# A change to a kernel

A Trainium2 kernel in raw Bass. Each change is traced through the code before it is run; then its result is given, and at the end why.

## The kernel

This version passes the check below. Parts that the changes do not touch are left out, as marked.

~~~python
import concourse.bass as bass
from concourse import mybir
F32, BF16 = mybir.dt.float32, mybir.dt.bfloat16
I32, U32 = mybir.dt.int32, mybir.dt.uint32
ALU, ACT, AX = mybir.AluOpType, mybir.ActivationFunctionType, mybir.AxisListType
P = 128
BIG = 1.0e30
EPS = 1.0e-5
NEG_SLOPE = 0.2
def note(nc, what): pass
def ceil_div(a, b):
    return -(-a // b)
class Engine:
    def __init__(self, nc, raw, name):
        self.raw, self.sem, self.count, self.waited = raw, nc.alloc_semaphore(name), 0, {}
    def done(self, instruction):
        self.count += 1
        instruction.then_inc(self.sem, 1)
        return (self.sem, self.count)
    def need(self, *marks):
        for mark in marks:
            if mark is None:
                continue
            if isinstance(mark, list):
                self.need(*mark)
                continue
            sem, value = mark
            if self.waited.get(sem.name, 0) < value:
                self.raw.wait_ge(sem, value)
                self.waited[sem.name] = value
        return self.raw
class Landing:
    def __init__(self, nc, name, n=1):
        self.sems, self.counts = [nc.alloc_semaphore(f"{name}{i}") for i in range(n)], [0] * n
    def sent(self, instruction, slot=0):
        self.counts[slot] += 16
        instruction.then_inc(self.sems[slot], 16)
        return (self.sems[slot], self.counts[slot])
    def all(self):
        return [(s, c) for s, c in zip(self.sems, self.counts) if c]
class Arena:
    def __init__(self, nc, nbytes):
        self.words = nbytes // 4
        self.whole = nc.alloc_sbuf_tensor("arena", [P, self.words], F32)
        self.used = 0
    def take(self, *dims, dtype=F32):
        n = 1
        for d in dims:
            n *= d
        size = 2 if dtype == BF16 else 4
        words = ceil_div(n * size, 4)
        words += words % 2
        assert self.used + words <= self.words, (self.used, words, self.words)
        view = self.whole[:, self.used:self.used + words]
        self.used += words
        if dtype != F32:
            view = view.bitcast(dtype)
        view = view[:, 0:n]
        if len(dims) == 2:
            return view.rearrange("p (a b) -> p a b", a=dims[0])
        if len(dims) == 3:
            return view.rearrange("p (a b c) -> p a b c", a=dims[0], b=dims[1])
        return view
def spread(ap, axis, n):
    v = ap.unsqueeze(axis)
    shape = list(v.shape)
    shape[axis] = n
    return v.to_broadcast(shape)
def build(nc, t, out):
    N, D = t["x"].shape
    E = t["src"].shape[0]
    H, HD = t["L0_gnn_al1"].shape
    NT, ET = ceil_div(N, P), ceil_div(E, P)
    NI = ET + NT - 1
    NIC = ceil_div(NI, P)
    LAST = N - (NT - 1) * P
    K = D // P
# ... lines 78 to 83 stand in the diff
    L = Engine(nc, nc.gpsimd, "gpsimd_done")
    Q = Engine(nc, nc.sync, "sync_done")
    def dram(name, shape, dtype=F32):
        return nc.dram_tensor(name, shape, dtype, kind="Internal").ap()
    def sbuf(name, shape, dtype=F32):
        return nc.alloc_sbuf_tensor(name, shape, dtype)[tuple(slice(None) for _ in shape)]
    bank = [nc.alloc_psum_tensor(f"bank{i}", [P, 512], F32)[:, :] for i in range(8)]
    bank_free = [None] * 8
    x = sbuf("x_nodes", [P, NT, D])
    ident = sbuf("ident", [P, P])
    iota = sbuf("iota_free", [P, P])
    ones = sbuf("ones", [P, P])
    ones16 = sbuf("ones16", [P, P], BF16)
    tri16 = sbuf("tri16", [P, P], BF16)
    iota_item = sbuf("iota_item", [P, 4])
    valid_row = sbuf("valid_row", [P, 1])
    stats = sbuf("ln_stats", [P, NT, 6])
# ... lines 101 to 108 stand in the diff
    edge_value = sbuf("edge_value", [P, N_COL])
# ... lines 110 to 117 stand in the diff
    x_dma = Landing(nc, "x_landed")
    m_ident0 = L.done(L.raw.memset(ident, 0.0))
    m_ones = L.done(L.raw.memset(ones, 1.0))
    m_ident = L.done(L.need(m_ident0).affine_select(
        out=ident, in_=ident, compare_op=ALU.not_equal, fill=1.0, base=0, pattern=[[-1, P]],
# ... lines 123 to 131 left out
    m_x0 = V.done(V.raw.memset(x[:, NT - 1, :], 0.0))
    half = (NT - 1) // 2
    for a, b in ((0, half), (half, NT - 1)):
        m_x = x_dma.sent(Q.raw.dma_start(
            x[:, a:b, :], t["x"][a * P:b * P, :].rearrange("(t p) d -> p t d", p=P)))
    m_x = x_dma.sent(Q.need(m_x0).dma_start(x[0:LAST, NT - 1, :], t["x"][(NT - 1) * P:N, :]))
    note(nc, "items")
# ... lines 139 to 145 stand in the diff
             V.done(V.raw.memset(pad_key, -5.0))]
    A = S
    n_pad = ET * P - E
    for rows, whole, pad in ((src_rows, t["src"], pad_node), (dst_rows, t["dst"], pad_far)):
        index_dma.sent(A.raw.dma_start(rows[0:E].rearrange("(a b) -> a b", a=16),
                                       whole.rearrange("(a b) -> a b", a=16)))
# ... lines 152 to 164 left out
    before = arena.take(NIC, ET)
# ... lines 166 to 173 left out
    bank_free[0] = m
# ... lines 175 to 180 left out
    with nc.allow_non_contiguous_dma(reason="one word per item"):
        m_it = index_dma.sent(Q.need(m_ni).dma_start(item_tile.rearrange("(c p) -> p c", p=P), node_tile_i))
        m_item_row = index_dma.sent(Q.need(m_it, m_rows).dma_start(item_tile_row, item_tile[0:NI].unsqueeze(0)))
    src_i = arena.take(NIC, P, dtype=U32)
    dst_i = arena.take(NIC, P, dtype=I32)
    gather_dma = Landing(nc, "item_rows_landed")
    for c in range(NIC):
        for rows, into in ((src_rows, src_i), (dst_rows, dst_i)):
            m_rows_in = gather_dma.sent(L.need(m_eu, m_rows, m_item_row).indirect_dma_start(
                out=into[:, c, :].bitcast(I32), out_offset=None, in_=rows.rearrange("(a b) -> a b", b=P),
                in_offset=bass.IndirectOffsetOnAxis(ap=edge_tile_u[:, c:c + 1], axis=0)))
# ... lines 192 to 200 left out
    m = V.done(V.need(m).scalar_tensor_tensor(inside, local, float(P), inside, ALU.is_lt, ALU.mult))
    m = V.done(V.need(m).scalar_tensor_tensor(dst_f, dst_f, 1.0, inside, ALU.add, ALU.mult))
    m_key = V.done(V.need(m).tensor_scalar(dst_f, dst_f, -1.0, None, ALU.add))
# ... lines 204 to 241 stand in the diff
    def ln_stats(m_in):
        for j in range(NT):
            m = V.done(V.need(m_in if not isinstance(m_in, dict) else m_in[j]).bn_stats(stats[:, j, :], x[:, j, :]))
# ... lines 245 to 253 left out
    class Buckets:
# ... lines 255 to 269 left out
        def scan(self):
            g, n, s, pre = self.groups, self.n, self.small, self.prefix
            m0 = V.done(V.raw.memset(pre[:, 0:1], 0.0))
            run = pre[:, 1:1 + g * n]
            m = V.done(V.need(self.m, m0).tensor_tensor_scan(run, run, run, 0.0, ALU.add, ALU.max))
            first = pre[:, 0:g * n].rearrange("p (b g) -> p b g", b=n)[:, :, 0]
            last = run.rearrange("p (b g) -> p b g", b=n)[:, :, g - 1]
            padded, self.end, shift, whole = s[:, 0, :], s[:, 1, :], s[:, 2, :], s[:, 3, :].bitcast(I32)
            m = V.done(V.need(m).tensor_tensor(padded, last, first, ALU.subtract))
            m = V.done(V.need(m).tensor_scalar(padded, padded, float(P - 1), None, ALU.add))
            m = V.done(V.need(m).tensor_copy(whole, padded))
            m = V.done(V.need(m).tensor_scalar(whole, whole, 7, 7, ALU.arith_shift_right, ALU.logical_shift_left))
            m = V.done(V.need(m).tensor_copy(padded, whole))
            m = V.done(V.need(m).tensor_tensor_scan(self.end, padded, padded, 0.0, ALU.add, ALU.max))
            m = V.done(V.need(m).tensor_tensor(shift, self.end, padded, ALU.subtract))
            m = V.done(V.need(m).tensor_tensor(shift, shift, first, ALU.subtract))
            base = pre[:, 0:g * n].rearrange("p (b g) -> p b g", b=n)
            self.m = V.done(V.need(m).tensor_tensor(base, base, spread(shift, 2, g), ALU.add))
# ... lines 288 to 300 left out
        def tile_row(self, n_tiles, compare, tiles_f, tiles_i, dram_row, row, landing):
            cols = ceil_div(n_tiles, P)
            m = V.done(V.need(m_iota).tensor_scalar(tiles_f, iota_item[:, 0:cols], float(P), None, ALU.mult))
            m = V.done(V.need(m, self.m).tensor_tensor(
                compare, spread(self.end, 1, cols), spread(tiles_f, 2, self.n), ALU.is_le))
            m = V.done(V.need(m).tensor_reduce(tiles_f, compare, AX.X, ALU.add))
            m = V.done(V.need(m).tensor_scalar(tiles_f, tiles_f, float(self.n - 1), None, ALU.min))
            m = V.done(V.need(m).tensor_copy(tiles_i, tiles_f))
            with nc.allow_non_contiguous_dma(reason="one word per tile"):
# ... lines 310 to 355 stand in the diff
    def gat(layer, W, al, ar, b, rows_of, before_slots, background):
        note(nc, f"gat{layer} feat")
        Q.need(before_slots)
# ... lines 359 to 369 left out
        def feat_transpose(j):
            rows, m_rows = rows_of(j)
            tb = bank[j % 2]
# ... lines 373 to 378 left out
        def feat_product(j):
            fb = bank[2 + j % 2]
            for k in range(K):
                m2 = T.done(T.need(m_rows_T[j], m_wext, bank_free[2 + j % 2]).matmul(
# ... lines 383 to 397 left out
            if j:
                m4 = feat_product(j - 1)
        m_er_nodes = m4
# ... lines 401 to 442 stand in the diff
                                 er_nodes.rearrange("p a b -> p (a b)")[:, bass.ds(r * H, H)],
# ... lines 444 to 571 stand in the diff
        V.need(m)
        marks = {}
        for j in range(NT):
            m = V.done(V.raw.tensor_tensor(hidden[:, j, :].rearrange("p (h d) -> p h d", h=H),
                                           acc[:, j, 0:D].rearrange("p (h d) -> p h d", h=H),
                                           spread(r_den[:, j, :], 2, HD), ALU.mult))
            m = V.done(V.need(m).tensor_tensor(hidden[:, j, :], hidden[:, j, :], bias, ALU.add))
            marks[j] = S.done(S.need(m).activation(hidden[:, j, :], hidden[:, j, :], ACT.Relu))
        return marks
    w_dma = [Landing(nc, f"w_items_landed{i}_") for i in range(ceil_div(NI, 64))]
    note(nc, "ln0")
    m_ln = ln_stats([m_x, m_x0])
# ... lines 584 to 604 stand in the diff
    sort_dma = Landing(nc, "sort_landed")
    buckets = Buckets(sort_member, N_COL, NT, sort_prefix, sort_work, sort_small, (0, 1))
    sort = {}
    def split(pos, pos_i, tile, row, m):
        m = V.done(V.need(m).tensor_copy(pos_i, pos))
        m = V.done(V.need(m).tensor_scalar(pos_i, pos_i, 7, None, ALU.arith_shift_right))
        m = V.done(V.need(m).tensor_copy(tile, pos_i))
        return V.done(V.need(m).scalar_tensor_tensor(row, tile, -float(P), pos, ALU.mult, ALU.add))
    def sort_begin():
# ... lines 614 to 620 stand in the diff
        m = V.done(V.need(m_in).tensor_scalar(sort_dst, sort_dst, 7, None, ALU.logical_shift_left))
        m2 = V.done(V.raw.tensor_scalar(sort_local, sort_src, P - 1, None, ALU.bitwise_and))
        m = V.done(V.need(m, m2).tensor_tensor(sort_local, sort_local, sort_dst, ALU.bitwise_or))
        m = V.done(V.need(m).tensor_copy(edge_value, sort_local))
        sort["value"] = V.done(V.need(m).tensor_scalar(edge_value, edge_value, 1.0, None, ALU.add))
# ... lines 626 to 634 left out
        sort["row"] = buckets.tile_row(NI, sort_cmp, sort_tiles_f, sort_tiles_i, sorted_tile, sorted_tile_row, sort_dma)
    sort_todo = [sort_begin]
    for a, b in buckets.chunks:
        sort_todo.append(lambda a=a, b=b: sort_members(a, b))
    for q in range(len(buckets.chunks)):
        sort_todo.append(lambda q=q: buckets.totals(q, sort["m"]))
    sort_todo.append(buckets.scan)
    for q in range(len(buckets.chunks)):
        sort_todo.append(lambda q=q: buckets.positions(q, sort_pos))
    sort_todo.append(sort_end)
    assert len(sort_todo) + 4 <= NG
# ... lines 646 to 656 stand in the diff
        if g == 0:
            sort["iota"] = L.done(L.need(h1[0]).iota(iota_tiles, [[1, NI]], base=0, channel_multiplier=0,
                                                     allow_small_or_imprecise_dtypes=True))
            return
        per = ceil_div(N_COL, NG - 4)
        for c in range((g - 1) * per, min(N_COL, g * per)):
            s = c % 8
            m1 = V.done(V.need(sort["m"], sort["iota"], sort.get(("inv", s))).tensor_scalar(
                to_row[:, s, :], iota, edge_to_row[:, c:c + 1], None, ALU.is_equal))
            m = V.done(V.raw.tensor_scalar(to_tile[:, s, :], iota_tiles, edge_to_tile[:, c:c + 1],
                                           edge_value[:, c:c + 1], ALU.is_equal, ALU.mult))
            sort[("inv", s)] = m = T.done(T.need(m, bank_free[INV]).matmul(
                bank[INV][:, 0:NI], to_row[:, s, :], to_tile[:, s, :], start=(c == 0), stop=(c == N_COL - 1)))
# ... lines 670 to 681 stand in the diff
    shared_dma = Landing(nc, "shared_weights_landed")
    wide2_dma = Landing(nc, "expert_weights2_landed")
    token_dma = Landing(nc, "token_rows_written", 4)
    tile_in_dma = Landing(nc, "expert_tile_in", 4)
    tile_out_dma = Landing(nc, "expert_tile_out", 2)
    pick_dma = Landing(nc, "expert_rows_picked", 4)
    misc_dma = Landing(nc, "tile_rows_moved")
    def experts(layer, m_x, n_exp, F, w1_dram, b1_dram, w2_dram, b2_dram, router, router_bias,
# ... lines 690 to 692 left out
        free = {}
        arena.used = base[0]
# ... lines 695 to 707 left out
        mask = arena.take(NT, n_exp + 1)
# ... lines 709 to 717 left out
        arena.used = w2_at
# ... lines 719 to 760 left out
        turned = {}
# ... lines 762 to 780 left out
        bank_free[lb] = m
# ... lines 782 to 828 left out
        m2 = V.done(V.raw.tensor_tensor(hit[:, 1, :, :], hit[:, 1, :, :], over(pair_w[:, 1, :]), ALU.mult))
# ... lines 830 to 838 left out
        m2 = V.done(V.need(m_valid, m).tensor_scalar(s4[:, 0:1], valid_row, -1.0, None, ALU.add))
# ... lines 840 to 845 left out
        m1 = V.done(V.raw.tensor_tensor(to_tile, spread(iota[:, 0:ntiles], 1, 2 * NT), spread(at_tile, 2, ntiles),
                                        ALU.is_equal))
# ... lines 848 to 853 left out
        mt = T.done(mt)
# ... lines 855 to 862 left out
        turned, masks = {}, {}
# ... lines 864 to 912 left out
        arena.used = work_at
# ... lines 914 to 995 left out
        arena.used = base[0]
# ... lines 997 to 1016 left out
        m_x[j] = m
# ... lines 1018 to 1022 left out
    arena.used = 0
# ... lines 1024 to 1071 left out
    lfree, turned = {}, {}
# ... lines 1073 to 1078 left out
        b_ = j % 2
# ... lines 1080 to 1082 left out
        turned[j] = bank_free[b_] = S.done(S.need(m, lfree.get(("n_T", b_))).activation(
            n_T[:, b_, :], bank[b_][:, 0:K * P], ACT.Copy))
    def add_product(j, which):
        b_ = j % 2
# ... lines 1087 to 1090 left out
        m_x[j] = bank_free[2 + b_] = V.done(V.need(m, m_x[j]).tensor_tensor(x[:, j, :], x[:, j, :], bank[2 + b_][:, 0:D], ALU.add))
# ... lines 1092 to 1104 left out
    m_acc = m_own
    for g in range(NG):
        n = min(G, NI - g * G)
        s0, half = (g % 4) * G, (g % 2) * G
# ... lines 1109 to 1113 left out
        m_oh = V.done(V.need(lfree.get(("hot", g % 2))).tensor_tensor(
            g_hot[:, half:half + n, :], spread(iota, 1, n),
            spread(s_loc[:, g * G:g * G + n], 2, P), ALU.is_equal))
# ... lines 1117 to 1156 left out
        b_ = j % 2
        mt = T.done(T.need(bank_free[b_]).transpose(bank[b_][0:E1, 0:P], mask[:, j, 0:E1], ident))
        mt = S.done(S.need(mt, efree.get(("mask_T", b_))).activation(mask_T[0:E1, b_, :], bank[b_][0:E1, 0:P], ACT.Copy))
        bank_free[b_] = mt
        mt = T.done(T.need(mt, bank_free[2 + b_]).matmul(bank[2 + b_][:, 0:D], mask_T[0:E1, b_, :], b2[0:E1, :],
                                                         start=True, stop=True))
# ... lines 1163 to 1181 left out
    arena.used = 0
# ... lines 1183 to 1212 left out
~~~

## The check

Each version is built for the chip and then run in the instruction-level simulator with its race detector on. The run must end, and the outputs must be finite and agree with the reference within bounds. A version can fail by a data race, a semaphore race, a deadlock, NaN or inf, wrong values, a read of memory that it has not written, or a refusal by the build. The simulator fills memory that was never written with NaN and refuses most reads of bytes that still belong to an earlier tile.

## Change 1, to the kernel above

~~~diff
--- before.py
+++ after.py
@@ -78,6 +78,11 @@
     ROW = D + H
     G = 4
     NG = ceil_div(NI, G)
+    CG = 4
+    CI = CG * G
+    NC = ceil_div(NI, CI)
+    LAG = 11
+    RING = 12
     V = Engine(nc, nc.vector, "vector_done")
     S = Engine(nc, nc.scalar, "scalar_done")
     T = Engine(nc, nc.tensor, "tensor_done")
@@ -101,8 +106,6 @@
     mean_var = sbuf("ln_mean_var", [P, NT, 2])
     rstd = sbuf("ln_rstd", [P, NT])
     item_tile_row = sbuf("item_tile_row", [1, NI], I32)
-    any_f_T = sbuf("any_fence_fwd", [H, P])
-    any_b_T = sbuf("any_fence_bwd", [H, P])
     N_COL = E // P + 1
     edge_to_tile = sbuf("edge_to_tile", [P, N_COL])
     edge_to_row = sbuf("edge_to_row", [P, N_COL])
@@ -110,8 +113,9 @@
     sorted_value = sbuf("sorted_value", [P, NI])
     arena = Arena(nc, 165 * 1024)
     item_local = arena.take(NIC * P)
-    lane_src = arena.take(NI, dtype=U32)
-    fence = arena.take(NI + 1)
+    item_src = arena.take(NIC * P, dtype=U32)
+    fence = arena.take(NC, CI + 3)
+    any_fence = arena.take(2, NC)
     gat_base = arena.used
     constants = Landing(nc, "constants_landed")
     index_dma = Landing(nc, "index_landed")
@@ -139,7 +143,6 @@
     pad_node, pad_far, pad_key = (arena.take(P, dtype=d)[0:1, :] for d in (I32, I32, F32))
     src_rows = dram("src_rows", (ET * P,), I32)
     dst_rows = dram("dst_rows", (ET * P,), I32)
-    src_stream = dram("src_stream", (NI * P,), U32)
     key_stream = dram("key_stream", (NI * P + 2,))
     item_tile = dram("item_tile", (NIC * P,), I32)
     m_pad = [V.done(V.raw.memset(pad_node, 0)), V.done(V.raw.memset(pad_far, 1 << 20)),
@@ -204,38 +207,42 @@
     stream_dma = Landing(nc, "stream_written")
     for c in range(NIC):
         n = min(P, NI - c * P)
-        m_st = stream_dma.sent(Q.need(m_rows_in).dma_start(
-            src_stream[c * P * P:(c * P + n) * P].rearrange("(a b) -> a b", b=P), src_i[0:n, c, :]))
         m_st = stream_dma.sent(Q.need(m_key).dma_start(
             key_stream[1 + c * P * P:1 + (c * P + n) * P].rearrange("(a b) -> a b", b=P), dst_f[0:n, c, :]))
     m_st = stream_dma.sent(Q.need(m_pad).dma_start(key_stream[0:1].unsqueeze(0), pad_key[:, 0:1]))
     m_st = stream_dma.sent(Q.raw.dma_start(key_stream[NI * P + 1:NI * P + 2].unsqueeze(0), pad_key[:, 1:2]))
-    keys = arena.take(NI + 2)
+    keys = arena.take(NC, CI + 2)
+    m_keys0 = V.done(V.raw.memset(keys, 0.0))
     lane_dma = Landing(nc, "lanes_landed")
-    lane_dma.sent(Q.need(m_st).dma_start(lane_src, src_stream.rearrange("(p c) -> p c", p=P)))
+    Q.need(m_st, m_keys0)
     with nc.allow_non_contiguous_dma(reason="the neighbours of each lane's ends"):
-        for at in (0, 1, 2):
-            view = key_stream[at:at + NI * P].rearrange("(p c) -> p c", p=P)
-            lo, hi = ((0, 1), (0, NI), (NI - 1, NI))[at]
-            m_lane = lane_dma.sent(Q.raw.dma_start(keys[:, at + lo:at + hi], view[:, lo:hi]))
-    m = V.done(V.need(m_lane).tensor_tensor(fence, keys[:, 1:NI + 2], keys[:, 0:NI + 1], ALU.not_equal))
-    m_fence = V.done(V.need(m).tensor_scalar(fence, fence, -BIG, None, ALU.mult))
-    any_f, any_b = arena.take(1), arena.take(1)
-    V.done(V.need(m_fence).tensor_reduce(any_f, fence[:, 0:NI], AX.X, ALU.min))
-    m = V.done(V.raw.tensor_reduce(any_b, fence[:, 1:NI + 1], AX.X, ALU.min))
-    rep = arena.take(2, H)
-    V.done(V.need(m).tensor_copy(rep[:, 0, :], any_f.to_broadcast([P, H])))
-    m = V.done(V.raw.tensor_copy(rep[:, 1, :], any_b.to_broadcast([P, H])))
-    T.need(m, m_ident).transpose(bank[1][0:H, 0:P], rep[:, 0, :], ident)
-    m = T.done(T.raw.transpose(bank[1][0:H, P:2 * P], rep[:, 1, :], ident))
-    V.done(V.need(m).tensor_copy(any_f_T, bank[1][0:H, 0:P]))
-    m_any = V.done(V.raw.tensor_copy(any_b_T, bank[1][0:H, P:2 * P]))
-    bank_free[1] = m_any
+        for k0, k1, n in ((0, NC - 1, CI), (NC - 1, NC, NI - (NC - 1) * CI)):
+            for at, lo, hi in ((0, 0, 1), (1, 0, n), (2, n - 1, n)):
+                first = at + k0 * CI * P
+                view = key_stream[first:first + (k1 - k0) * n * P].rearrange("(k p c) -> p k c", p=P, c=n)
+                m_lane = lane_dma.sent(Q.raw.dma_start(keys[:, k0:k1, at + lo:at + hi], view[:, :, lo:hi]))
+    m = V.done(V.raw.memset(fence, 1.0))
+    m = V.done(V.need(m_lane, m).tensor_tensor(fence[:, :, 1:CI + 2], keys[:, :, 1:CI + 2], keys[:, :, 0:CI + 1],
+                                               ALU.not_equal))
+    n_last = NI - (NC - 1) * CI
+    m = V.done(V.need(m).memset(fence[:, NC - 1, n_last + 2:n_last + 3], 1.0))
+    m = V.done(V.need(m).tensor_scalar(fence, fence, -BIG, None, ALU.mult))
+    m_fence = m
+    V.need(m_fence)
+    for k0, k1, n in ((0, NC - 1, CI), (NC - 1, NC, n_last)):
+        V.done(V.raw.tensor_reduce(any_fence[:, 0, k0:k1], fence[:, k0:k1, 1:n + 1], AX.X, ALU.min))
+        m_any = V.done(V.raw.tensor_reduce(any_fence[:, 1, k0:k1], fence[:, k0:k1, 2:n + 2], AX.X, ALU.min))
+    src_f = arena.take(NIC, P)
+    m = V.done(V.need(m_rows_in).tensor_copy(src_f, src_i))
+    for c in range(NIC):
+        mt = T.done(T.need(m, m_ident).transpose(bank[3][:, c * P:(c + 1) * P], src_f[:, c, :], ident))
+    m_src = V.done(V.need(mt).tensor_copy(item_src, bank[3][:, 0:NIC * P]))
+    bank_free[3] = m_src
     for c in range(NIC):
         mt = T.done(T.need(m_local, m_ident).transpose(bank[2][:, c * P:(c + 1) * P], local[:, c, :], ident))
     m_item_local = V.done(V.need(mt).tensor_copy(item_local, bank[2][:, 0:NIC * P]))
     bank_free[2] = m_item_local
-    m_items = [m_item_local, m_fence, m_any, m_lane, m_item_row]
+    m_items = [m_item_local, m_fence, m_any, m_src, m_item_row]
     E0, F0 = t["L0_ffn_b1p"].shape
     E1, F1 = t["L1_ffn_b1"].shape
     max_tiles = [(2 * N + e * (P - 1)) // P for e in (E0, E1)]
@@ -310,46 +317,55 @@
                 m = landing.sent(Q.need(m).dma_start(dram_row.rearrange("(c p) -> p c", p=P), tiles_i))
             return landing.sent(Q.need(m).dma_start(row, dram_row[0:n_tiles].unsqueeze(0)))
     arena.used = gat_base
-    spill = dram("spilled_features", (NI * P, D))
-    er_slots = dram("er_slots", (NI * P, H))
-    w_slots = dram("w_slots", (NI * P, H))
+    el_slots = dram("el_slots", (NC * CI * P, H))
+    top_slots = dram("top_slots", (NC * CI * P, H))
     tables = [dram(f"table{n}", (N, ROW)) for n in range(2)]
-    hidden = arena.take(NT, D)
     acc = arena.take(NT, ROW)
-    fwd = arena.take(H, NI)
-    top = arena.take(H, NI)
-    after_idle = arena.used
-    el = arena.take(H, NI)
-    er_lane = arena.take(NI, H)
-    per_item = arena.take(NI, H)
-    ring = arena.take(4 * G, ROW)
-    ring_b = ring.rearrange("p a b -> p (a b)")[:, 0:4 * G * D].rearrange("p (a b) -> p a b", b=D)
+    ring = arena.take(RING * G, ROW)
+    hidden = ring.rearrange("p a b -> p (a b)")[:, 0:NT * D].rearrange("p (a b) -> p a b", b=D)
     messages_at = arena.used
     messages = arena.take(2 * G, ROW)
+    one_hot = arena.take(2 * G, P)
+    one_hot_T = arena.take(2 * G, P)
+    sum_hot = arena.take(2 * G, P)
     after_messages, arena.used = arena.used, messages_at
     a_rows = arena.take(2, D)
     a_prod = arena.take(K, D)
     rows_in = arena.take(2, D)
     rows_T = arena.take(2, K * P)
+    feats = arena.take(3, ROW)
+    r_den = arena.take(NT, H)
     assert arena.used <= after_messages
     arena.used = after_messages
-    one_hot = arena.take(2 * G, P)
-    one_hot_T = arena.take(2 * G, P)
     w_ext = arena.take(K, D + 2 * H)
     bias = arena.take(D)
     er_nodes = arena.take(NT, H)
-    feats = arena.take(3, ROW)
-    r_den = arena.take(NT, H)
-    carry = arena.take(H)
+    er_item = arena.take(3 * CI, H)
+    w_item = arena.take(2 * CI, H)
+    top_item = arena.take(CI, H)
+    slot_in = arena.take(CI, H)
+    slot_out = arena.take(CI, H)
+    el_flat = arena.take(H * (CI + 2))
+    fwd_flat = arena.take(H * (CI + 2))
+    top_flat = arena.take(H * (CI + 2))
+    mask_f_flat = arena.take(H * (CI + 2))
+    mask_b_flat = arena.take(H * (CI + 2))
+    carry = arena.take(2 * H)
     carry_T = arena.take(P + 1)
-    carry_back = arena.take(H)
+    any_T = arena.take(P)
+    enter = arena.take(H)
+    past = arena.take(2)
+    seam = arena.take(6, H + 2)
+    match = arena.take(2)
+    factor = arena.take(H)
+    sort_space = arena.used
     table_dma = Landing(nc, "table_rows_written", 3)
     weight_dma = Landing(nc, "gat_weights_landed")
-    gathered = Landing(nc, "rows_gathered", 4)
-    spilled = Landing(nc, "rows_spilled", 4)
-    slot_dma = Landing(nc, "slots_moved")
-    back_dma = Landing(nc, "features_back", 4)
-    er_dma = Landing(nc, "er_slots_written")
+    gathered = Landing(nc, "rows_gathered", RING)
+    el_out_dma = Landing(nc, "el_slots_written", 2)
+    el_in_dma = Landing(nc, "el_lanes_landed")
+    top_out_dma = Landing(nc, "top_slots_written")
+    top_in_dma = Landing(nc, "top_items_landed")
     tile_regs_v = [nc.vector.alloc_register(f"node_tile_v{i}") for i in range(G)]
     tile_regs_t = [nc.tensor.alloc_register(f"node_tile_t{i}") for i in range(G)]
     free = {}
@@ -401,42 +417,43 @@
         m_table = table_dma.all()
         note(nc, f"gat{layer} A")
         L.need(m_table)
+        sum_banks = ((6, 7, 3), (6, 7, 0, 1))[layer]
+        m_acc0 = V.done(V.raw.memset(acc, 0.0))
+        acc_flat = acc.rearrange("p a b -> p (a b)")
+        by_head = lambda rows_: rows_.rearrange("p c h -> p h c")
+        heads = lambda flat, n: flat[:, 0:H * (n + 2)].rearrange("p (h c) -> p h c", h=H)
+        marks = {}
         def gather_group(g):
-            n = min(G, NI - g * G)
-            s0 = (g % 4) * G
+            n, s0 = min(G, NI - g * G), (g % RING) * G
             for k in range(n):
                 c = g * G + k
-                m_g = gathered.sent(L.need(m_items, free.get(("ring", g % 4))).indirect_dma_start(
+                m_g = gathered.sent(L.need(m_items, free.get(("ring", g % RING))).indirect_dma_start(
                     out=ring[:, s0 + k, :], out_offset=None, in_=tables[layer],
-                    in_offset=bass.IndirectOffsetOnAxis(ap=lane_src[:, c:c + 1], axis=0)), g % 4)
-            return m_g
-        def keep_group(g, m_g):
-            n, s0 = min(G, NI - g * G), (g % 4) * G
-            m_el = S.done(S.need(m_g).activation(el[:, :, g * G:g * G + n],
-                                                 ring[:, s0:s0 + n, D:ROW].rearrange("p c h -> p h c"), ACT.Copy))
-            m_sp = spilled.sent(Q.need(m_g).dma_start(
-                spill.rearrange("(p c) d -> p c d", p=P)[:, g * G:g * G + n, :], ring[:, s0:s0 + n, 0:D]), g % 4)
-            free[("ring", g % 4)] = [m_el, m_sp]
-            return m_el
+                    in_offset=bass.IndirectOffsetOnAxis(ap=item_src[:, c:c + 1], axis=0)), g % RING)
+            marks[("gathered", g)] = m_g
+        def el_out(g):
+            n, s0 = min(G, NI - g * G), (g % RING) * G
+            k = g // CG
+            marks[("el_out", k)] = el_out_dma.sent(Q.need(marks[("gathered", g)], marks.get(("el_in", k - 2))).dma_start(
+                el_slots[g * G * P:(g * G + n) * P, :].rearrange("(i p) h -> p i h", p=P),
+                ring[:, s0:s0 + n, D:ROW]), k % 2)
         def er_one_hot(g):
-            n, half, tb = min(G, NI - g * G), (g % 2) * G, bank[4 + g % 2]
+            n, half, tb = min(G, NI - g * G), (g % 2) * G, bank[4]
             m_oh = V.done(V.need(m_items, free.get(("one_hot", g % 2))).tensor_tensor(
                 one_hot[:, half:half + n, :], spread(iota, 1, n),
                 spread(item_local[:, g * G:g * G + n], 2, P), ALU.is_equal))
             for k in range(n):
-                m = T.done(T.need(m_oh, bank_free[4 + g % 2]).transpose(
+                m = T.done(T.need(m_oh, bank_free[4]).transpose(
                     tb[:, k * P:(k + 1) * P], one_hot[:, half + k, :], ident))
-            free[("one_hot", g % 2)] = marks[("transposed", g)] = m
-        def er_turn(g):
-            n, half, tb = min(G, NI - g * G), (g % 2) * G, bank[4 + g % 2]
-            m = S.done(S.need(marks[("transposed", g)], free.get(("one_hot_T", g % 2))).activation(
+            free[("one_hot", g % 2)] = m
+            m = S.done(S.need(m, free.get(("one_hot_T", g % 2))).activation(
                 one_hot_T[:, half:half + n, :], tb[:, 0:n * P].rearrange("p (a b) -> p a b", b=P), ACT.Copy))
-            bank_free[4 + g % 2] = marks[("turned", g)] = m
+            bank_free[4] = marks[("turned", g)] = m
         def er_product(g):
-            n, half, eb = min(G, NI - g * G), (g % 2) * G, bank[6 + g % 2]
+            n, half, eb = min(G, NI - g * G), (g % 2) * G, bank[5]
             T.need(m_er_nodes, m_item_row)
             T.raw.reg_load(tile_regs_t[0:n], item_tile_row[:, g * G:g * G + n])
-            T.need(marks[("turned", g)], bank_free[6 + g % 2])
+            T.need(marks[("turned", g)], bank_free[5])
             for k in range(n):
                 r = T.raw.snap(tile_regs_t[k], min_val=0, max_val=NT - 1)
                 m = T.raw.matmul(eb[:, k * H:(k + 1) * H], one_hot_T[:, half + k, :],
@@ -444,128 +461,194 @@
                                  start=True, stop=True)
             free[("one_hot_T", g % 2)] = marks[("er", g)] = T.done(m)
         def er_keep(g):
-            n, eb = min(G, NI - g * G), bank[6 + g % 2]
-            m_ei = V.done(V.need(marks[("er", g)]).tensor_copy(per_item[:, g * G:g * G + n, :],
-                                                             eb[:, 0:n * H].rearrange("p (a b) -> p a b", b=H)))
-            bank_free[6 + g % 2] = m_ei
-            if g % 16 == 15 or g == NG - 1:
-                a, b_ = (g // 16) * 16 * G, min(NI, g * G + G)
-                marks["er_written"] = er_dma.sent(Q.need(m_ei).dma_start(
-                    er_slots[a * P:b_ * P, :].rearrange("(i p) h -> p i h", p=P), per_item[:, a:b_, :]))
-        marks, m_gathered = {}, {}
-        for g in range(NG + 3):
-            if g < NG:
-                m_gathered[g] = gather_group(g)
-                er_one_hot(g)
-            if 1 <= g < NG + 1:
-                er_turn(g - 1)
-            if 2 <= g < NG + 2:
-                er_product(g - 2)
-                m_el = keep_group(g - 2, m_gathered[g - 2])
-            if g >= 3:
-                er_keep(g - 3)
-            if g < NG:
-                background(g)
-        m_es = marks["er_written"]
-        m_el_all, m_spilled = m_el, spilled.all()
-        m_er = slot_dma.sent(Q.need(m_es).dma_start(er_lane, er_slots.rearrange("(p c) h -> p c h", p=P)))
-        note(nc, f"gat{layer} max")
-        def scan(to, data, mask, start, backwards):
-            for h in range(H):
-                o, d, f = to[:, h, :], data[:, h, :], mask
-                if backwards:
-                    o, d, f = o[:, ::-1], d[:, ::-1], f[:, ::-1]
-                m = V.done(V.raw.tensor_tensor_scan(o, f, d, start if start.__class__ is float else start[:, h:h + 1],
-                                                    ALU.add, ALU.max))
-            return m
-        def carry_in(ends, any_T, backwards, m):
-            m = V.done(V.need(m).tensor_copy(carry, ends))
-            m = T.done(T.need(m, bank_free[0]).transpose(bank[0][0:H, 0:P], carry, ident))
-            m2 = V.done(V.raw.memset(carry_T[0:H, :], -BIG))
-            o, f, d = (carry_T[0:H, 0:P], any_T, bank[0][0:H, 0:P]) if backwards else (
-                carry_T[0:H, 1:P + 1], any_T, bank[0][0:H, 0:P])
+            n, at = min(G, NI - g * G), (g * G) % (3 * CI)
+            bank_free[5] = marks[("er_kept", g // CG)] = V.done(
+                V.need(marks[("er", g)], marks.get(("weights", g // CG - 3))).tensor_copy(
+                    er_item[:, at:at + n, :], bank[5][:, 0:n * H].rearrange("p (a b) -> p a b", b=H)))
+        def size(k):
+            return min(CI, NI - k * CI)
+        def el_in(k):
+            n = size(k)
+            marks[("el_in", k)] = el_in_dma.sent(Q.need(marks[("el_out", k)], marks.get(("el_turned", k - 1))).dma_start(
+                slot_in[:, 0:n, :], el_slots[k * CI * P:(k * CI + n) * P, :].rearrange("(p c) h -> p c h", p=P)))
+        def carries(k, ends, backwards, m):
+            d = 1 if backwards else 0
+            free["carry_copied"] = V.done(V.need(m, free.get("carry")).tensor_copy(carry[:, 0:H], ends))
+            m = V.done(V.raw.tensor_copy(carry[:, H:2 * H], any_fence[:, d, k:k + 1].to_broadcast([P, H])))
+            T.need(m, bank_free[2]).transpose(bank[2][0:H, 0:P], carry[:, 0:H], ident)
+            m = free["carry"] = T.done(T.raw.transpose(bank[2][0:H, P:2 * P], carry[:, H:2 * H], ident))
+            marks["turned_ends"] = [m, S.done(S.need(m, free.get("any_T")).activation(
+                any_T[0:H, :], bank[2][0:H, P:2 * P], ACT.Copy))]
+        def carries_in(k, backwards):
+            first = k == 0 or backwards
+            ends_T, any_ = bank[2][0:H, 0:P], any_T[0:H, :]
+            edge = P if backwards else 0
+            if first:
+                m = V.done(V.need(free.get("carry_T")).memset(carry_T[0:H, edge:edge + 1], -BIG))
+                start = -BIG
+            else:
+                m = V.done(V.need(free.get("carry_T"), marks["past"]).tensor_copy(carry_T[0:H, 0:1], past[0:H, 0:1]))
+                start = past[0:H, 0:1]
+            to = carry_T[0:H, 0:P] if backwards else carry_T[0:H, 1:P + 1]
             if backwards:
-                o, f, d = o[:, ::-1], f[:, ::-1], d[:, ::-1]
-            m = V.done(V.need(m, m2).tensor_tensor_scan(o, f, d, -BIG, ALU.add, ALU.max))
+                to, ends_T, any_ = to[:, ::-1], ends_T[:, ::-1], any_[:, ::-1]
+            m = free["any_T"] = V.done(V.need(m, marks["turned_ends"]).tensor_tensor_scan(
+                to, any_, ends_T, start, ALU.add, ALU.max))
+            if not backwards:
+                marks["past"] = V.done(V.need(m).tensor_copy(past[0:H, 0:1], carry_T[0:H, P:P + 1]))
             at = 1 if backwards else 0
-            m = T.done(T.need(m).transpose(bank[0][:, P:P + H], carry_T[0:H, at:at + P], ident[0:H, 0:H]))
-            m = V.done(V.need(m).tensor_copy(carry_back, bank[0][:, P:P + H]))
-            bank_free[0] = m
-            return m
-        V.need(m_el_all)
-        m = scan(fwd, el, fence[:, 0:NI], -BIG, False)
-        m = carry_in(fwd[:, :, NI - 1], any_f_T, False, m)
-        V.need(m)
-        m = scan(fwd, el, fence[:, 0:NI], carry_back, False)
-        V.need(m)
-        m = scan(top, fwd, fence[:, 1:NI + 1], -BIG, True)
-        m = carry_in(top[:, :, 0], any_b_T, True, m)
-        V.need(m)
-        m = scan(top, fwd, fence[:, 1:NI + 1], carry_back, True)
-        er_hc = er_lane.rearrange("p c h -> p h c")
-        V.done(V.need(m, m_er).tensor_tensor(el, el, er_hc, ALU.add))
-        m = V.done(V.raw.tensor_tensor(top, top, er_hc, ALU.add))
-        V.done(V.need(m).scalar_tensor_tensor(el, el, NEG_SLOPE, el, ALU.mult, ALU.max))
-        m = V.done(V.raw.scalar_tensor_tensor(top, top, NEG_SLOPE, top, ALU.mult, ALU.max))
-        m = V.done(V.need(m).tensor_tensor(el, el, top, ALU.subtract))
-        m = S.done(S.need(m).activation(er_lane.rearrange("p c h -> p h c"), el, ACT.Exp))
-        m = slot_dma.sent(Q.need(m).dma_start(w_slots.rearrange("(p c) h -> p c h", p=P), er_lane))
-        m_w_items, m_w_slots, CH = {}, [m, m_er], 64
-        def load_weights(i):
-            a, b_ = i * CH, min(NI, (i + 1) * CH)
-            m_w_items[i] = w_dma[i].sent(Q.need(m_w_slots).dma_start(
-                per_item[:, a:b_, :], w_slots[a * P:b_ * P, :].rearrange("(i p) h -> p i h", p=P)))
-        note(nc, f"gat{layer} B")
-        m_acc = V.done(V.raw.memset(acc, 0.0))
-        acc_flat = acc.rearrange("p a b -> p (a b)")
-        Q.need(m_spilled, m_el_all)
-        def load_features(g):
-            n, s0 = min(G, NI - g * G), (g % 4) * G
-            marks[("features", g)] = back_dma.sent(Q.need(free.get(("ring", g % 4))).dma_start(
-                ring_b[:, s0:s0 + n, :], spill[g * G * P:(g * G + n) * P, :].rearrange("(i p) d -> p i d", p=P)), g % 4)
+            free["carry_T"] = m = T.done(T.need(m).transpose(bank[2][:, 2 * P:2 * P + H], carry_T[0:H, at:at + P],
+                                                             ident[0:H, 0:H]))
+            marks["entering"] = m
+        def chunk_steps(k):
+            n = size(k)
+            el_h, fwd, top = heads(el_flat, n), heads(fwd_flat, n), heads(top_flat, n)
+            whole = slice(0, H * (n + 2))
+            forwards = lambda: V.done(V.raw.tensor_tensor_scan(
+                fwd_flat[:, whole], mask_f_flat[:, whole], el_flat[:, whole], -BIG, ALU.add, ALU.max))
+            backwards = lambda: V.done(V.raw.tensor_tensor_scan(
+                top_flat[:, whole][:, ::-1], mask_b_flat[:, whole][:, ::-1], fwd_flat[:, whole][:, ::-1], -BIG,
+                ALU.add, ALU.max))
+            def lanes():
+                S.need(marks[("el_in", k)], marks.get("fwd_scanned"), marks.get("bwd_scanned"))
+                marks[("el_turned", k)] = S.done(S.raw.activation(el_h[:, :, 1:n + 1], by_head(slot_in[:, 0:n, :]), ACT.Copy))
+                S.done(S.raw.activation(heads(mask_f_flat, n), spread(fence[:, k, 0:n + 2], 1, H), ACT.Copy))
+                marks["lanes"] = S.done(S.raw.activation(heads(mask_b_flat, n), spread(fence[:, k, 1:n + 3], 1, H),
+                                                         ACT.Copy))
+            def forward_scan():
+                V.need(marks.get("fwd_scanned"))
+                V.done(V.raw.memset(el_h[:, :, n + 1], -BIG))
+                m = V.done(V.raw.memset(el_h[:, :, 0], -BIG))
+                V.need(m, marks["lanes"], marks.get("bwd_scanned"))
+                carries(k, fwd[:, :, n], False, forwards())
+            def forward_carry():
+                carries_in(k, False)
+            def backward_scan():
+                m = V.done(V.need(marks["entering"], marks.get("seam_read")).tensor_copy(enter, bank[2][:, 2 * P:2 * P + H]))
+                bank_free[2] = m
+                m = V.done(V.need(m).tensor_copy(el_h[:, :, 0], enter))
+                marks["fwd_scanned"] = m = forwards() if V.need(m) else None
+                m = V.done(V.need(m).memset(fwd[:, :, n + 1], -BIG))
+                V.need(m, marks.get(("top_turned", k - 1)))
+                carries(k, top[:, :, 1], True, backwards())
+            def backward_carry():
+                carries_in(k, True)
+            def to_items():
+                m = V.done(V.need(marks["entering"]).tensor_copy(fwd[:, :, n + 1], bank[2][:, 2 * P:2 * P + H]))
+                bank_free[2] = m
+                V.need(m, free["carry_copied"])
+                marks["bwd_scanned"] = m = backwards()
+                m = marks[("top_turned", k)] = S.done(S.need(m, marks.get(("top_out", k - 1))).activation(
+                    slot_out[:, 0:n, :], top[:, :, 1:n + 1].rearrange("p h c -> p c h"), ACT.Copy))
+                slots = top_slots[k * CI * P:(k * CI + n) * P, :]
+                m = marks[("top_out", k)] = top_out_dma.sent(Q.need(m).dma_start(
+                    slots.rearrange("(p c) h -> p c h", p=P), slot_out[:, 0:n, :]))
+                marks[("top_in", k)] = top_in_dma.sent(Q.need(m, marks.get(("weights", k - 1))).dma_start(
+                    top_item[:, 0:n, :], slots.rearrange("(i p) h -> p i h", p=P)))
+            def weights():
+                at, row0, er0 = (k * CI) % (2 * CI), (k * CI) % (RING * G), (k * CI) % (3 * CI)
+                er, w, tp = er_item[:, er0:er0 + n, :], w_item[:, at:at + n, :], top_item[:, 0:n, :]
+                V.need(marks[("er_kept", k)], [marks[("gathered", g)] for g in range(k * CG, min(NG, (k + 1) * CG))],
+                       free.get(("w_item", k % 2)))
+                V.done(V.raw.tensor_tensor(w, ring[:, row0:row0 + n, D:ROW], er, ALU.add))
+                m = V.done(V.need(marks[("top_in", k)]).tensor_tensor(tp, tp, er, ALU.add))
+                V.need(m)
+                V.done(V.raw.scalar_tensor_tensor(w, w, NEG_SLOPE, w, ALU.mult, ALU.max))
+                m = V.done(V.raw.scalar_tensor_tensor(tp, tp, NEG_SLOPE, tp, ALU.mult, ALU.max))
+                m = V.done(V.need(m).tensor_tensor(w, w, tp, ALU.subtract))
+                marks[("w", k)] = S.done(S.need(m).activation(w, w, ACT.Exp))
+                if k:
+                    seam_factor(k, er, top)
+                marks[("weights", k)] = m
+            return [lanes, forward_scan, forward_carry, backward_scan, backward_carry, to_items, weights]
+        def seam_factor(k, er, top):
+            old, new, same, row = seam[0:1, 0, 0:H], seam[0:1, 1, 0:H], seam[0:1, 2, 0:1], seam[0:1, 3, 0:H + 1]
+            V.done(V.raw.tensor_tensor(old, enter[0:1, :], er[0:1, 0, :], ALU.add))
+            V.done(V.raw.tensor_tensor(new, top[0:1, :, 1], er[0:1, 0, :], ALU.add))
+            m = V.done(V.raw.tensor_scalar(same, fence[0:1, k, 1:2], 0.0, None, ALU.is_equal))
+            V.need(m)
+            V.done(V.raw.scalar_tensor_tensor(old, old, NEG_SLOPE, old, ALU.mult, ALU.max))
+            m = V.done(V.raw.scalar_tensor_tensor(new, new, NEG_SLOPE, new, ALU.mult, ALU.max))
+            m = V.done(V.need(m).tensor_tensor(old, old, new, ALU.subtract))
+            m = V.done(V.need(m, free.get("seam_row")).tensor_scalar(row[:, 0:H], old, same, None, ALU.mult))
+            m2 = V.done(V.raw.tensor_copy(row[:, H:H + 1], item_local[0:1, k * CI:k * CI + 1]))
+            marks["seam_read"] = m2
+            m = S.done(S.need(m).activation(row[:, 0:H], row[:, 0:H], ACT.Exp))
+            m = free["seam_row"] = T.done(T.need(m, m2, bank_free[2]).matmul(
+                bank[2][:, 3 * P:3 * P + H + 1], ones[0:1, :], row, start=True, stop=True))
+            marks[("factor", k)] = bank_free[2] = m
+        def rescale(k, at, m_acc):
+            V.need(marks[("factor", k)])
+            m = V.done(V.raw.tensor_tensor(match[:, 0:1], iota_item[:, 0:1], bank[2][:, 3 * P + H:3 * P + H + 1],
+                                           ALU.is_equal))
+            m = V.done(V.need(m).tensor_scalar(match[:, 1:2], match[:, 0:1], 0.0, None, ALU.is_equal))
+            m = V.done(V.need(m).tensor_scalar(factor, bank[2][:, 3 * P:3 * P + H], match[:, 0:1], match[:, 1:2],
+                                               ALU.mult, ALU.add))
+            bank_free[2] = m
+            rows_ = acc_flat[:, at]
+            V.need(m, m_acc)
+            m = V.done(V.raw.tensor_tensor(rows_[:, 0:D].rearrange("p (h d) -> p h d", h=H),
+                                           rows_[:, 0:D].rearrange("p (h d) -> p h d", h=H),
+                                           spread(factor, 2, HD), ALU.mult))
+            return V.done(V.raw.tensor_tensor(rows_[:, D:ROW], rows_[:, D:ROW], factor, ALU.mult))
         def make_messages(g):
-            n, s0, half = min(G, NI - g * G), (g % 4) * G, (g % 2) * G
-            w_g = per_item[:, g * G:g * G + n, :]
-            m_wi = m_w_items[(g * G) // CH]
+            n, s0, half = min(G, NI - g * G), (g % RING) * G, (g % 2) * G
+            k_, at = g // CG, (g * G) % (2 * CI)
+            w_g = w_item[:, at:at + n, :]
             msg = messages[:, half:half + n, :]
-            m1 = L.done(L.need(marks[("features", g)], m_wi, free.get(("messages", g % 2))).tensor_tensor(
+            m1 = L.done(L.need(marks[("gathered", g)], marks[("w", k_)], free.get(("messages", g % 2))).tensor_tensor(
                 msg[:, :, 0:D].rearrange("p i (h d) -> p i h d", h=H),
-                ring_b[:, s0:s0 + n, :].rearrange("p i (h d) -> p i h d", h=H),
+                ring[:, s0:s0 + n, 0:D].rearrange("p i (h d) -> p i h d", h=H),
                 spread(w_g, 3, HD), ALU.mult))
-            free[("ring", g % 4)] = m1
-            m2 = S.done(S.need(m_wi, free.get(("messages", g % 2))).activation(msg[:, :, D:ROW], w_g, ACT.Copy))
-            m_oh = V.done(V.need(free.get(("one_hot", g % 2))).tensor_tensor(
-                one_hot[:, half:half + n, :], spread(iota, 1, n),
+            m2 = S.done(S.need(marks[("w", k_)], free.get(("messages", g % 2))).activation(msg[:, :, D:ROW], w_g, ACT.Copy))
+            free[("w_item", k_ % 2)] = [m1, m2]
+            free[("ring", g % RING)] = [m1, marks[("el_out", k_)], marks[("weights", k_)]]
+            m_oh = V.done(V.need(free.get(("sum_hot", g % 2))).tensor_tensor(
+                sum_hot[:, half:half + n, :], spread(iota, 1, n),
                 spread(item_local[:, g * G:g * G + n], 2, P), ALU.is_equal))
             for k in range(n):
-                ob = (g * G + k) % 8
+                ob = sum_banks[(g * G + k) % len(sum_banks)]
                 m = T.done(T.need(m1, m2, m_oh, bank_free[ob]).matmul(
-                    bank[ob][:, 0:ROW], one_hot[:, half + k, :], messages[:, half + k, :], start=True, stop=True))
-                marks[("sum", g, k)] = m
-            free[("one_hot", g % 2)] = free[("messages", g % 2)] = m
-        def add_sums(g, m_acc):
+                    bank[ob][:, 0:ROW], sum_hot[:, half + k, :], messages[:, half + k, :], start=True, stop=True))
+                bank_free[ob] = marks[("sum", g, k)] = m
+                add_sum(g, k, ob)
+            free[("sum_hot", g % 2)] = free[("messages", g % 2)] = m
+        def add_sum(g, k, ob):
             n = min(G, NI - g * G)
-            V.raw.reg_load(tile_regs_v[0:n], item_tile_row[:, g * G:g * G + n])
-            for k in range(n):
-                ob = (g * G + k) % 8
-                r = V.raw.snap(tile_regs_v[k], min_val=0, max_val=NT - 1)
-                V.need(marks[("sum", g, k)], m_acc)
-                at = bass.ds(r * ROW, ROW)
-                m_acc = V.done(V.raw.tensor_tensor(acc_flat[:, at], acc_flat[:, at], bank[ob][:, 0:ROW], ALU.add))
-                bank_free[ob] = m_acc
-            return m_acc
-        for g in range(3):
-            load_features(g)
-        load_weights(0)
-        for g in range(NG + 1):
-            if g % (CH // G) == 2 and g // (CH // G) + 1 < len(w_dma):
-                load_weights(g // (CH // G) + 1)
-            if g + 3 < NG:
-                load_features(g + 3)
-            if g < NG:
-                make_messages(g)
-            if g:
-                m_acc = add_sums(g - 1, m_acc)
+            if k == 0:
+                V.raw.reg_load(tile_regs_v[0:n], item_tile_row[:, g * G:g * G + n])
+            r = V.raw.snap(tile_regs_v[k], min_val=0, max_val=NT - 1)
+            at = bass.ds(r * ROW, ROW)
+            m_acc = marks["acc"]
+            if k == 0 and g % CG == 0 and g:
+                m_acc = rescale(g // CG, at, m_acc)
+            V.need(marks[("sum", g, k)], m_acc)
+            marks["acc"] = bank_free[ob] = V.done(
+                V.raw.tensor_tensor(acc_flat[:, at], acc_flat[:, at], bank[ob][:, 0:ROW], ALU.add))
+        marks["acc"] = m_acc0
+        todo = {}
+        for k in range(NC):
+            last = min(NG, (k + 1) * CG) - 1
+            for i, f in enumerate(chunk_steps(k)):
+                todo.setdefault(last + 1 + i + (i > 0), []).append(f)
+        for s in range(NG + LAG):
+            if s < NG:
+                gather_group(s)
+                er_one_hot(s)
+            if 1 <= s <= NG:
+                er_product(s - 1)
+                el_out(s - 1)
+                if s % CG == 0 or s == NG:
+                    el_in((s - 1) // CG)
+            if 2 <= s < NG + 2:
+                er_keep(s - 2)
+            for f in todo.get(s, ()):
+                f()
+            if s >= LAG:
+                make_messages(s - LAG)
+            if s < NG:
+                background(s)
+        m_acc = marks["acc"]
         note(nc, f"gat{layer} end")
         m = V.done(V.need(m_acc).tensor_scalar(r_den, acc[:, :, D:ROW], 1e-30, None, ALU.max))
         m = V.done(V.need(m).reciprocal(r_den, r_den))
@@ -584,21 +667,22 @@
     def ln_tile(j):
         return rows_in[:, j % 2, :], ln_rows(rows_in[:, j % 2, :], j, m_ln, free.get(("rows", j % 2)))
     keep = arena.used
-    arena.used = gat_base
-    sort_member = arena.take(N_COL, NT, dtype=BF16)
+    arena.used = sort_space
+    x_flat = x.rearrange("p a b -> p (a b)")
+    member_words = ceil_div(N_COL * NT, 2)
+    sort_member = x_flat[:, 0:member_words].bitcast(BF16)[:, 0:N_COL * NT].rearrange("p (a b) -> p a b", a=N_COL)
+    sort_work = x_flat[:, member_words:member_words + 1024].rearrange("p (a b) -> p a b", a=2)
+    sort_tile = x_flat[:, member_words + 1024:member_words + 1024 + N_COL]
     sort_prefix = arena.take(N_COL * NT + 1)
-    sort_work = arena.take(2, 512)
     sort_small = arena.take(4, NT)
     sort_src = arena.take(N_COL, dtype=I32)
     sort_dst = arena.take(N_COL, dtype=I32)
     sort_local = arena.take(N_COL, dtype=I32)
-    sort_tile = arena.take(N_COL)
     sort_pos = arena.take(N_COL)
     sort_void = arena.take(N_COL)
     sort_cmp = arena.take(NIC, NT)
     sort_tiles_f = arena.take(NIC)
     sort_tiles_i = arena.take(NIC, dtype=I32)
-    assert arena.used <= after_idle
     arena.used = keep
     sorted_tile_row = sbuf("sorted_tile_row", [1, NI], I32)
     sorted_tile = dram("sorted_tile", (NIC * P,), I32)
@@ -614,7 +698,7 @@
         full = (N_COL - 1) * P
         m = [V.done(V.raw.memset(sort_src[:, N_COL - 1:N_COL], 1 << 20)),
              V.done(V.raw.memset(sort_dst[:, N_COL - 1:N_COL], 0))]
-        Q.need(m, table_dma.all())
+        Q.need(m)
         for whole, to in ((t["src"], sort_src), (t["dst"], sort_dst)):
             sort_dma.sent(Q.raw.dma_start(to[:, 0:N_COL - 1], whole[0:full].rearrange("(p c) -> p c", p=P)))
             m_in = sort_dma.sent(Q.raw.dma_start(to[0:E - full, N_COL - 1:N_COL], whole[full:E].unsqueeze(1)))
@@ -646,11 +730,10 @@
     def sort_step(g):
         if g >= 4 and sort_todo:
             sort_todo.pop(0)()
-    arena.used = gat_base + NT * D + 64
+    arena.used = sort_space
     to_row = arena.take(8, P)
     to_tile = arena.take(8, NI)
     iota_tiles = arena.take(NI)
-    assert arena.used <= after_idle
     arena.used = keep
     INV = 3
     def invert_step(g):
@@ -670,12 +753,16 @@
             if c == N_COL - 1:
                 sort["sorted"] = bank_free[INV] = V.done(V.need(m).tensor_copy(sorted_value, bank[INV][:, 0:NI]))
     h1 = gat(0, t["L0_gnn_W1"], t["L0_gnn_al1"], t["L0_gnn_ar1"], t["L0_gnn_b1"], ln_tile,
-             [m_fence, m_any, m_item_local, m_lane, stream_dma.all(), ], sort_step)
+             [m_items], sort_step)
+    m_x0 = V.done(V.need(sort["m"]).memset(x[:, NT - 1, :], 0.0))
+    x_back = Landing(nc, "x_back")
+    x_back.sent(Q.need(m_x0).dma_start(x[:, 0:NT - 1, :], t["x"][0:(NT - 1) * P, :].rearrange("(t p) d -> p t d", p=P)))
+    m_x_back = x_back.sent(Q.raw.dma_start(x[0:LAST, NT - 1, :], t["x"][(NT - 1) * P:N, :]))
     h2 = gat(1, t["L0_gnn_W2"], t["L0_gnn_al2"], t["L0_gnn_ar2"], t["L0_gnn_b2"],
              lambda j: (hidden[:, j, :], h1[j]), list(h1.values()), invert_step)
     m_x = {}
     for j in range(NT):
-        m_x[j] = V.done(V.need(h2[j]).tensor_tensor(x[:, j, :], x[:, j, :], hidden[:, j, :], ALU.add))
+        m_x[j] = V.done(V.need(h2[j], m_x_back).tensor_tensor(x[:, j, :], x[:, j, :], hidden[:, j, :], ALU.add))
     arena.used = 0
     probs_dma = Landing(nc, "router_landed")
     wide_dma = Landing(nc, "expert_weights_landed")
~~~

### Trace

1. Hunks in order.
- Constants: CG=4, CI=16 items per chunk, NC chunks, LAG=11, RING=12.
- `any_f_T`/`any_b_T` go. `lane_src` becomes `item_src`; `fence` becomes [NC, 19]; `any_fence` is [2, NC].
- `src_stream` goes. Keys are laid out per chunk, and bank 3 turns the source rows.
- Layout: `spill`, `er_slots`, `w_slots`, `fwd`, `el` go. `hidden` lies in `ring`. New are `el_flat`, `fwd_flat`, `top_flat`, `mask_f_flat`, `mask_b_flat`, `seam` and new Landings.
- Phase A: gathers, `el_out`, er through banks 4 and 5, chunk steps with carries in bank 2.
- Phase B is folded into the same loop, with sums in banks (6,7,3) or (6,7,0,1) and a rescale at chunk seams.
- The sort scratch moves partly into `x`, which is reloaded from DRAM through `x_back`; `sort_space` replaces the old base.

2. Keys and fence. For a chunk of n, column 0 is 1.0, and columns 1 to n+1 compare `keys[1..n+1]` with `keys[0..n]`. Column 18 stays 1.0, and in the last chunk `n_last + 2` is set again. After the multiply by -BIG, the padding columns cut one head's scan from the next. Three DMAs write disjoint columns of `keys` after `Q.need(m_st, m_keys0)`. All three count on one semaphore, but the wait is for the full final total, so every increment is needed. This part closes.

3. Is the flattened scan right? Forward: `fwd[0] = max(state - BIG, el[0])`, `fwd[1] = max(fwd[0] + fence[1], el[1])`. Backward uses `fence[:, k, 1:n + 3]`, so `top[n]` sees `fence[n+1]`, and column n+1 sees -BIG. The second runs put `enter` in `el[0]` and the incoming backward carry in `fwd[n+1]`. The arithmetic is sound, provided each mask still belongs to chunk k at both of its backward scans.

4. Seam: old is `enter[0:1, :]` plus er, new is `top[0:1, :, 1]` plus er. Their leaky difference is multiplied by `same`; a new node gives exp(0)=1. The factor is applied before the first add of the chunk. The algebra closes.

5. Emission times. `todo.setdefault(last + 1 + i + (i > 0), [])` with seven steps gives, relative to `last`: lanes +1, forward_scan +3, forward_carry +4, backward_scan +5, backward_carry +6, to_items +7, weights +8.
- Chunk 0, last=3: lanes 4, forward_scan 6, forward_carry 7, backward_scan 8, backward_carry 9, to_items 10, weights 11.
- Chunk 1, last=7: lanes 8, forward_scan 10.
- A middle chunk 5, last=23: lanes 24, to_items 30; chunk 6 lanes is at 28.
At step 8 the list holds backward_scan(0), then lanes(1).

6. What does lanes(1) wait for? `S.need(marks[("el_in", k)], marks.get("fwd_scanned"), marks.get("bwd_scanned"))`. `marks` is read as the code is emitted. `fwd_scanned` was set by backward_scan(0) just before, so `el_flat` and `mask_f_flat` are free: both of chunk 0's forward scans are done. `bwd_scanned` is written only in `to_items`, and chunk 0's is emitted at step 10. At step 8, in this call of `gat`, the lookup gives None, and `need` skips None.

7. What does lanes(1) write? `heads(mask_b_flat, n)` from `fence[:, 1, 1:19]`. There is one `mask_b_flat`, with no double slot. Chunk 0's to_items then runs `backwards()`, which reads `mask_b_flat[:, whole][:, ::-1]`, the same H*18 words.

8. Does something else order the two? The first backward scan of chunk 0 is covered: `carries` puts an ACT copy of `any_T` on the scalar queue behind a transpose, and that transpose follows the scan. This copy precedes lanes(1) on the queue. The second scan is not covered that way. ACT waits for nothing produced by it before the mask write.
The reverse direction: does VectorE wait for lanes(1) before the scan at step 10? `marks["lanes"]` of chunk 1 is needed only by forward_scan(1), emitted after to_items(0) in step 10. to_items waits for `marks["entering"]`, a TensorE transpose emitted in step 9. Its predecessors in step 9 on that queue need `marks[("turned", 8)]`, an ACT copy emitted at the top of step 8, before lanes(1). VectorE's one-hot in step 10 waits for the transposes of step 8, and er_keep(8) for the product of step 9. None reaches behind the mask copy. `make_messages` begins only at step 11. The bodies of the sort background in layer 0 are partly left out; in layer 1 `invert_step` is printed and after step 0 waits on VectorE, TensorE and GpSimd marks only, so there the pair stands open on printed lines.

9. The engines run their own streams and meet only through semaphores, as the Trainium skill's architecture overview states. The ACT write of `mask_b_flat` and the VectorE read of it are therefore unordered.

10. A later chunk: chunk 5 backward_scan 28, lanes(6) 28, to_items(5) 30. Here `bwd_scanned` is chunk 4's, from step 26. make_messages at 28 and 29 puts ACT copies behind lanes(6), and the adds on VectorE wait for their sums. So VectorE reaches to_items(5) after the mask was replaced: its second backward scan uses chunk 6's fences. That is ordered but gives wrong maxima, a second consequence of the same stale mark.

11. Last chunk: if it has fewer than four groups, its lanes moves still earlier and can precede the previous backward_scan, leaving even `fwd_scanned` stale. N and E are not printed, so this stays conditional.

12. Other places, briefly.
- Ring: gather g reuses slot g%12, freed by make_messages(g-12), emitted at step g-1, with `m1`, `el_out`, `weights` in the list. It closes.
- `slot_in`: `el_in` waits for `el_turned` of k-1. It closes.
- `x`: the memset waits for `sort["m"]`; the final adds wait for `m_x_back`.
- `seam_read` guards `enter`. Bank 2's `bank_free[2]` is handed on at each use.
- Space in the arena cannot be totalled without D, H and NT.

13. Weighing: the earliest fault is the `mask_b_flat` overwrite by lanes(1) against to_items(0), unordered at the start of a layer and certain as a missing edge whatever the timing. The wrong maxima of later chunks would show only in a comparison after the run. The race detector is expected to stop first, with a data race.

Verdict before the run: it fails with a data race (chance of passing: 5 in 100).

### Result

The version failed with a data race.

~~~text
RaceCondition: Single-core race (core 0)
WRITE(arena) without proper synchronization with prior op READ(arena) that updates table_rows_written1 to 128, but this WRITE only waited on table_rows_written1 >= 112. The prior op is SDMA packets on HWDGE queue of SP (qSPDynamicHW) engines 0,1,2,3,4,5,6,7,8,9,10,11,12,13,14,15 (#43 on engine 0).
Prior Instruction I-615 :  SP DMACopy wait:S[vector_done]>=166 out=[dt.float32@table0_set+743424:[[264, 128], [1, 264]]] in=[dt.float32@arena_set+23154:[[42240, 128], [1, 264]]] queue=qSPDynamicHW mode=Copy oob_is_err=True cce_op=AluOpType.bypass single_packet=False ant_dge_precooked=True  update:S[table_rows_written1]+=16
Current Instruction I-657 : DVE TensorTensor out=[dt.float32@arena_set+22954:[[42240, 128], [1, 512]]] in=[dt.float32@iota_free_set:[[128, 128], [0, 4], [1, 128]], dt.float32@arena_set:[[42240, 128], [1, 4], [0, 128]]] op=AluOpType.is_equal  update:S[vector_done]++1
~~~

## Trying a fix

The prior instruction is SP's `table0` store, which reads 264 words of `feats` at arena word 23154 and raises `table_rows_written1` to 128. The current one is VectorE's write of `one_hot`, 512 words from 22954; it knows only 112. The change moved `feats` into the scratch laid over `messages` and `one_hot`: with D=256 and H=8, `feats` starts at 2048 words past `messages_at` and `one_hot` at 2112. Only GpSimd waits for `m_table`. VectorE must wait too, before its first write; later writers follow it. Beyond that message, steps 5 to 8 found `mask_b_flat` overwritten before `to_items`, so its copy moves to `forward_carry`. The last chunk keeps the regular spacing. Bank 2 also lets VectorE read beside TensorE writes, so two waits close that.

~~~diff
--- before.py
+++ after.py
@@ -418,4 +418,5 @@
         note(nc, f"gat{layer} A")
         L.need(m_table)
+        V.need(m_table)
         sum_banks = ((6, 7, 3), (6, 7, 0, 1))[layer]
         m_acc0 = V.done(V.raw.memset(acc, 0.0))
@@ -493,5 +494,5 @@
             if backwards:
                 to, ends_T, any_ = to[:, ::-1], ends_T[:, ::-1], any_[:, ::-1]
-            m = free["any_T"] = V.done(V.need(m, marks["turned_ends"]).tensor_tensor_scan(
+            m = free["any_T"] = V.done(V.need(m, marks["turned_ends"], marks.get(("factor", k - 1))).tensor_tensor_scan(
                 to, any_, ends_T, start, ALU.add, ALU.max))
             if not backwards:
@@ -513,6 +514,5 @@
                 S.need(marks[("el_in", k)], marks.get("fwd_scanned"), marks.get("bwd_scanned"))
                 marks[("el_turned", k)] = S.done(S.raw.activation(el_h[:, :, 1:n + 1], by_head(slot_in[:, 0:n, :]), ACT.Copy))
-                S.done(S.raw.activation(heads(mask_f_flat, n), spread(fence[:, k, 0:n + 2], 1, H), ACT.Copy))
-                marks["lanes"] = S.done(S.raw.activation(heads(mask_b_flat, n), spread(fence[:, k, 1:n + 3], 1, H),
+                marks["lanes"] = S.done(S.raw.activation(heads(mask_f_flat, n), spread(fence[:, k, 0:n + 2], 1, H),
                                                          ACT.Copy))
             def forward_scan():
@@ -524,4 +524,6 @@
             def forward_carry():
                 carries_in(k, False)
+                marks["mask_b"] = S.done(S.need(marks.get("bwd_scanned")).activation(
+                    heads(mask_b_flat, n), spread(fence[:, k, 1:n + 3], 1, H), ACT.Copy))
             def backward_scan():
                 m = V.done(V.need(marks["entering"], marks.get("seam_read")).tensor_copy(enter, bank[2][:, 2 * P:2 * P + H]))
@@ -530,5 +532,5 @@
                 marks["fwd_scanned"] = m = forwards() if V.need(m) else None
                 m = V.done(V.need(m).memset(fwd[:, :, n + 1], -BIG))
-                V.need(m, marks.get(("top_turned", k - 1)))
+                V.need(m, marks["mask_b"], marks.get(("top_turned", k - 1)))
                 carries(k, top[:, :, 1], True, backwards())
             def backward_carry():
@@ -579,5 +581,5 @@
             marks[("factor", k)] = bank_free[2] = m
         def rescale(k, at, m_acc):
-            V.need(marks[("factor", k)])
+            V.need(marks[("factor", k)], marks["entering"])
             m = V.done(V.raw.tensor_tensor(match[:, 0:1], iota_item[:, 0:1], bank[2][:, 3 * P + H:3 * P + H + 1],
                                            ALU.is_equal))
@@ -629,5 +631,5 @@
         todo = {}
         for k in range(NC):
-            last = min(NG, (k + 1) * CG) - 1
+            last = (k + 1) * CG - 1
             for i, f in enumerate(chunk_steps(k)):
                 todo.setdefault(last + 1 + i + (i > 0), []).append(f)
~~~

Every table store lands before VectorE reuses `feats`. The backward mask of chunk k is now copied after `to_items` of chunk k-1 and before the first backward scan of k. All added waits name work already emitted, so no cycle appears, and the last `weights` falls at most at step NG+10, inside the loop. No space is added. Left-out sort bodies and the many reused buffers could still hold another fault, so the odds stay moderate. Chance of passing: 66 in 100.

The patched version failed with a data race.

~~~text
PsumBankConflict: PSUM bank conflict (core 0): DVE READ(bank5) and the earlier PE WRITE(bank5) both use PSUM bank 5, partitions 0-31, and nothing orders them: the earlier instruction is PE instruction #129 and engine DVE is only synchronized with PE instructions through #121. Two engines may not access one 2048-byte PSUM bank within the same 32-partition quadrant at the same time, reads included and whether or not their bytes overlap (here partitions 0-127 on PE and 0-127 on DVE): the bank is one single-ported RAM per partition and the hardware does not arbitrate. On trn2 the NEFF runs to completion and NRT reports TRAINIUM_NC_ERROR_TYPE_PSUM_COLLISION (NRT_EXEC_COMPLETED_WITH_ERR, code 1004), a colliding read can return corrupted data and a colliding Activation or DVE write is mostly dropped; measured for every pairing of a PE write, an Activation read or write and a DVE read or write in one block, clean across quadrants and across banks. Order the two with a semaphore wait, or put them on different banks. (neuron-cc's scheduler fences such pairs, in a pass concourse does not run; T
~~~

### A second try, on top of the first

The `feats` race is gone; an earlier slip that it hid now shows. The message, cut at its end, says VectorE reads bank 5 while PE instruction #129 writes it, VectorE knowing PE only through #121. In step s the loop emits `er_product(s - 1)` before `er_keep(s - 2)`. The product takes `bank_free[5]`, which then holds only the mark of `er_keep(s - 3)`, so at s=2 it holds none from the layer's keeps. The product of group s-1 may thus overwrite the same columns that `er_keep(s - 2)` still has to read. The change set this off by folding banks 6 and 7 into the single bank 5 while keeping the two-bank order. The repair must record the keep before the next product; swapping the two blocks does it. Bank 4 is turned inside `er_one_hot`, in order.

~~~diff
--- before.py
+++ after.py
@@ -638,4 +638,6 @@
                 gather_group(s)
                 er_one_hot(s)
+            if 2 <= s < NG + 2:
+                er_keep(s - 2)
             if 1 <= s <= NG:
                 er_product(s - 1)
@@ -643,6 +645,4 @@
                 if s % CG == 0 or s == NG:
                     el_in((s - 1) // CG)
-            if 2 <= s < NG + 2:
-                er_keep(s - 2)
             for f in todo.get(s, ()):
                 f()
~~~

Each product now waits for the keep of the group before it, and each keep waits for its own product, emitted one step earlier, so the two alternate without a cycle. The `weights` mark three chunks back is still emitted before the keep that asks for it. Bank 2 was recounted and its reads and writes alternate; the sum banks do too. What remains is risk in left-out sort bodies and in the flattened scans' values, neither reached yet. Chance of passing: 66 in 100.

The patched version passed the check.

The pass confirms the `V.need(m_table)` wait and the swapped `er_keep` and `er_product`; it was not run on a chip. They cure both reported faults. The mask, bank 2 and last-chunk hunks had no run of their own and stay unproven. "Each product now waits for the keep of the group before it" is false for group 0, which has none. The one er bank gives up overlapping a product with the previous keep.

## Why change 1 failed

Engines meet only through semaphores, and a DMA's data is settled only at its full count, as the Trainium skill's DMA page states. Before the change `feats` had its own words after `one_hot_T`. On a chip VectorE could overwrite feature rows while the DMA reads them, leaving a wrong table.

For the second fault, `bank_free` guards a bank only if its reader is emitted before the next writer. Formerly `bank[6 + g % 2]` kept neighbouring groups apart.

The trace in hindsight. The forecast was right, but by a wrong cause: no step looked at `feats`, which step 1's layout line omits. Step 13's "the earliest fault is the `mask_b_flat` overwrite" is false: the reported write is `er_one_hot(0)` in loop step 0, before lanes(1) in step 8. Step 12's "Bank 2's `bank_free[2]` is handed on at each use" is false: `carries_in` read bank 2 after `marks["turned_ends"]` only, with no wait for the seam matmul emitted before it in the same loop step, and `rescale` then read the bank with no wait for the transpose that `carries_in` had just emitted. Step 12 also passed over bank 5, where the first patched run stopped. Step 2's "Three DMAs" is a miscount: the loop sends three for each of two chunk ranges, six in all, and the wait for the final total still covers them. The stale `bwd_scanned` of steps 6 to 10 recounts correctly as a further fault, though no run reported it. The patched version lacks it: `mask_b_flat` is filled in `forward_carry`, at last+4, after the previous chunk's `to_items` at last+3. Step 8 leaned partly on left-out sort bodies.

To carry over. When a buffer is moved into scratch that overlays others, add up the overlay's offsets against every buffer behind it, and check that every first write there is ordered, by its own wait or through another engine's, after the last use of the words it overwrites, whether that use is by a DMA or by an engine. When two alternating banks become one, emit the reader before the next writer takes the bank's mark.
